# Semaphore counts and cross-engine waits around the output store, the FFN PSUM banks and the shared `zl`/`fo` buffer

A Trainium2 kernel in raw Bass, reviewed for correctness before it was run.

## The reference

~~~python
import numpy as np
import jax
import jax.numpy as jnp
def _softmax(x, axis=-1):
    return jax.nn.softmax(x, axis=axis)
def _gelu(x):
    return jax.nn.gelu(x, approximate=True)
def _silu(x):
    return jax.nn.silu(x)
def _sigmoid(x):
    return jax.nn.sigmoid(x)
def _layernorm(x, axis=-1, eps=1e-05):
    m = jnp.mean(x, axis=axis, keepdims=True)
    v = jnp.var(x, axis=axis, keepdims=True)
    return (x - m) / jnp.sqrt(v + eps)
def _scatter_add(tgt, idx, src, axis=0):
    return tgt.at[idx].add(src)
def _segment_sum(src, seg, n):
    return jax.ops.segment_sum(src, seg, n)
kernel_name = 'mk_adaln_d1_jaxref_r8_264d21'
def setup_inputs(seed: int=0):
    np.random.seed(seed)
    _w = jnp.asarray
    def _L0_attn_setup():
        import jax, jax.numpy as jnp
        import numpy as np
        D, STATE, CONV = (128, 16, 4)
        B_, L_ = (8, 256)
        def _ssm_forward(x, conv_w, conv_b, Wd, bd, Wb, Wc, log_a, Wg, bg, Wo, bo):
            b, l, d = x.shape
            xt = jnp.transpose(x, (0, 2, 1))
            xc = jax.lax.conv_general_dilated(xt, conv_w, window_strides=(1,), padding=[(CONV - 1, 0)], feature_group_count=d, dimension_numbers=('NCH', 'OIH', 'NCH'))
            xc = jnp.transpose(xc + conv_b[None, :, None], (0, 2, 1))
            xc = jax.nn.silu(xc)
            delta = jax.nn.softplus(jnp.einsum('bld,ed->ble', xc, Wd) + bd)
            Bm = jnp.einsum('bld,nd->bln', xc, Wb)
            Cm = jnp.einsum('bld,nd->bln', xc, Wc)
            A = -jnp.exp(log_a)
            def step(h, inputs):
                dt, bt, ct, xt_ = inputs
                decay = jnp.exp(A[None] * dt[:, :, None])
                inp = dt[:, :, None] * xt_[:, :, None] * bt[:, None, :]
                h = decay * h + inp
                y = jnp.einsum('bdn,bn->bd', h, ct)
                return (h, y)
            h0 = jnp.zeros((b, d, STATE), dtype=x.dtype)
            seq = (jnp.moveaxis(delta, 1, 0), jnp.moveaxis(Bm, 1, 0), jnp.moveaxis(Cm, 1, 0), jnp.moveaxis(xc, 1, 0))
            _, ys = jax.lax.scan(step, h0, seq)
            y = jnp.moveaxis(ys, 0, 1)
            gate = jax.nn.sigmoid(jnp.einsum('bld,ed->ble', x, Wg) + bg)
            return jnp.einsum('bld,ed->ble', y * gate, Wo) + bo
        key = jax.random.key(seed)
        ks = jax.random.split(key, 12)
        s = 0.02
        return {'x': jax.random.normal(ks[0], (B_, L_, D), dtype=jnp.float32), 'conv_w': jax.random.normal(ks[1], (D, 1, CONV), dtype=jnp.float32) * s, 'conv_b': jnp.zeros((D,), dtype=jnp.float32), 'Wd': jax.random.normal(ks[2], (D, D), dtype=jnp.float32) * s, 'bd': jnp.zeros((D,), dtype=jnp.float32), 'Wb': jax.random.normal(ks[3], (STATE, D), dtype=jnp.float32) * s, 'Wc': jax.random.normal(ks[4], (STATE, D), dtype=jnp.float32) * s, 'log_a': jnp.log(jnp.tile(jnp.linspace(1.0, STATE, STATE, dtype=jnp.float32), (D, 1))), 'Wg': jax.random.normal(ks[5], (D, D), dtype=jnp.float32) * s, 'bg': jnp.zeros((D,), dtype=jnp.float32), 'Wo': jax.random.normal(ks[6], (D, D), dtype=jnp.float32) * s, 'bo': jnp.zeros((D,), dtype=jnp.float32)}
    _L0_attn_in = _L0_attn_setup()
    def _L0_ffn_setup():
        import jax, jax.numpy as jnp
        import numpy as np
        NUM_EXPERTS = 8
        TOP_K = 2
        key = jax.random.key(seed)
        ks = jax.random.split(key, 5)
        B, L, E, H, N = (2, 256, 128, 256, NUM_EXPERTS)
        return {'x': jax.random.normal(ks[0], (B, L, E), dtype=jnp.float32), 'gate_kernel': jax.random.normal(ks[1], (E, N), dtype=jnp.float32) / np.sqrt(E), 'w0_kernel': jax.random.normal(ks[2], (N, E, H), dtype=jnp.float32) / np.sqrt(E), 'w1_kernel': jax.random.normal(ks[3], (N, E, H), dtype=jnp.float32) / np.sqrt(E), 'wo_kernel': jax.random.normal(ks[4], (N, H, E), dtype=jnp.float32) / np.sqrt(H)}
    _L0_ffn_in = _L0_ffn_setup()
    _L0_c = _w((lambda *s: np.random.randn(*s).astype(np.float32) * 0.05)(1, 128))
    _L0_wmod = _w((lambda *s: np.random.randn(*s).astype(np.float32) * 0.05)(128, 6 * 128) * 128 ** (-0.5))
    _d = {'L0_attn_x': _L0_attn_in['x'], 'L0_attn_conv_w': _L0_attn_in['conv_w'], 'L0_attn_conv_b': _L0_attn_in['conv_b'], 'L0_attn_Wd': _L0_attn_in['Wd'], 'L0_attn_bd': _L0_attn_in['bd'], 'L0_attn_Wb': _L0_attn_in['Wb'], 'L0_attn_Wc': _L0_attn_in['Wc'], 'L0_attn_log_a': _L0_attn_in['log_a'], 'L0_attn_Wg': _L0_attn_in['Wg'], 'L0_attn_bg': _L0_attn_in['bg'], 'L0_attn_Wo': _L0_attn_in['Wo'], 'L0_attn_bo': _L0_attn_in['bo'], 'L0_ffn_gate_kernel': _L0_ffn_in['gate_kernel'], 'L0_ffn_w0_kernel': _L0_ffn_in['w0_kernel'], 'L0_ffn_w1_kernel': _L0_ffn_in['w1_kernel'], 'L0_ffn_wo_kernel': _L0_ffn_in['wo_kernel'], 'L0_c': _L0_c, 'L0_wmod': _L0_wmod}
    _x0 = _d['L0_attn_x']
    _d['L0_attn_x'] = jax.random.normal(jax.random.fold_in(jax.random.key(seed), 1), (1, 2048, 128), dtype=_x0.dtype)
    del _x0
    return _d
def reference(L0_attn_x, L0_attn_conv_w, L0_attn_conv_b, L0_attn_Wd, L0_attn_bd, L0_attn_Wb, L0_attn_Wc, L0_attn_log_a, L0_attn_Wg, L0_attn_bg, L0_attn_Wo, L0_attn_bo, L0_ffn_gate_kernel, L0_ffn_w0_kernel, L0_ffn_w1_kernel, L0_ffn_wo_kernel, L0_c, L0_wmod):
    def _L0_attn_ref(x, conv_w, conv_b, Wd, bd, Wb, Wc, log_a, Wg, bg, Wo, bo):
        import jax, jax.numpy as jnp
        import numpy as np
        D, STATE, CONV = (128, 16, 4)
        B_, L_ = (8, 256)
        def _ssm_forward(x, conv_w, conv_b, Wd, bd, Wb, Wc, log_a, Wg, bg, Wo, bo):
            b, l, d = x.shape
            xt = jnp.transpose(x, (0, 2, 1))
            xc = jax.lax.conv_general_dilated(xt, conv_w, window_strides=(1,), padding=[(CONV - 1, 0)], feature_group_count=d, dimension_numbers=('NCH', 'OIH', 'NCH'))
            xc = jnp.transpose(xc + conv_b[None, :, None], (0, 2, 1))
            xc = jax.nn.silu(xc)
            delta = jax.nn.softplus(jnp.einsum('bld,ed->ble', xc, Wd) + bd)
            Bm = jnp.einsum('bld,nd->bln', xc, Wb)
            Cm = jnp.einsum('bld,nd->bln', xc, Wc)
            A = -jnp.exp(log_a)
            def step(h, inputs):
                dt, bt, ct, xt_ = inputs
                decay = jnp.exp(A[None] * dt[:, :, None])
                inp = dt[:, :, None] * xt_[:, :, None] * bt[:, None, :]
                h = decay * h + inp
                y = jnp.einsum('bdn,bn->bd', h, ct)
                return (h, y)
            h0 = jnp.zeros((b, d, STATE), dtype=x.dtype)
            seq = (jnp.moveaxis(delta, 1, 0), jnp.moveaxis(Bm, 1, 0), jnp.moveaxis(Cm, 1, 0), jnp.moveaxis(xc, 1, 0))
            _, ys = jax.lax.scan(step, h0, seq)
            y = jnp.moveaxis(ys, 0, 1)
            gate = jax.nn.sigmoid(jnp.einsum('bld,ed->ble', x, Wg) + bg)
            return jnp.einsum('bld,ed->ble', y * gate, Wo) + bo
        return _ssm_forward(x, conv_w, conv_b, Wd, bd, Wb, Wc, log_a, Wg, bg, Wo, bo)
    def _L0_ffn_ref(x, gate_kernel, w0_kernel, w1_kernel, wo_kernel):
        import jax, jax.numpy as jnp
        import numpy as np
        NUM_EXPERTS = 8
        TOP_K = 2
        B, L, E = x.shape
        gate_logits = jnp.einsum('ble,en->bln', x, gate_kernel)
        top_k_weights, top_k_indices = jax.lax.top_k(gate_logits, TOP_K)
        softmax_probs = jax.nn.softmax(top_k_weights.astype(jnp.float32), axis=-1)
        weights = jnp.zeros_like(gate_logits)
        b_idx = jnp.arange(B)[:, None, None]
        l_idx = jnp.arange(L)[:, None]
        weights = weights.at[b_idx, l_idx, top_k_indices].set(softmax_probs)
        layer_w0 = jnp.einsum('ble,neh->blnh', x, w0_kernel)
        layer_w1 = jnp.einsum('ble,neh->blnh', x, w1_kernel)
        layer_mult = jax.nn.silu(layer_w0) * layer_w1
        intermediate = jnp.einsum('blnh,nhe->blne', layer_mult, wo_kernel)
        output = jnp.einsum('blne,bln->ble', intermediate, weights)
        return output
    x = L0_attn_x
    mod = (_silu(L0_c) @ L0_wmod).reshape(L0_c.shape[0], 6, 1, -1)
    sa, ca, ga, sb, cb, gb = (mod[:, 0], mod[:, 1], mod[:, 2], mod[:, 3], mod[:, 4], mod[:, 5])
    ga = (2 * (ga >= 0) - 1) * jnp.maximum(jnp.abs(ga), 0.25)
    gb = (2 * (gb >= 0) - 1) * jnp.maximum(jnp.abs(gb), 0.25)
    h = _layernorm(x, axis=-1) * (1 + ca) + sa
    x = x + ga * _L0_attn_ref(h, L0_attn_conv_w, L0_attn_conv_b, L0_attn_Wd, L0_attn_bd, L0_attn_Wb, L0_attn_Wc, L0_attn_log_a, L0_attn_Wg, L0_attn_bg, L0_attn_Wo, L0_attn_bo)
    h = _layernorm(x, axis=-1) * (1 + cb) + sb
    x = x + gb * _L0_ffn_ref(h, L0_ffn_gate_kernel, L0_ffn_w0_kernel, L0_ffn_w1_kernel, L0_ffn_wo_kernel)
    return x
_drawn_inputs = setup_inputs
def setup_inputs(seed=0):
    import zlib
    import numpy as np
    out = dict(_drawn_inputs(seed))
    spreads = {'L0_attn_conv_b': (0.0, 0.8),
     'L0_attn_bd': (0.0, 0.8),
     'L0_attn_bg': (0.0, 0.8),
     'L0_attn_bo': (0.0, 0.278)}
    factors = {'L0_attn_conv_w': 8.0,
     'L0_attn_Wd': 8.0,
     'L0_attn_Wb': 8.0,
     'L0_attn_Wc': 8.0,
     'L0_attn_log_a': 8.0,
     'L0_attn_Wg': 8.0,
     'L0_attn_Wo': 8.0}
    for name, (base, spread) in spreads.items():
        noise = np.random.default_rng([zlib.crc32(name.encode()), seed]).standard_normal(out[name].shape)
        drawn = base * np.exp(spread * noise) if base else spread * noise
        out[name] = jnp.asarray(drawn.astype(out[name].dtype))
    for name, factor in factors.items():
        out[name] = (out[name] * factor).astype(out[name].dtype)
    return out
~~~

## The kernel before

This version passed the check below.

~~~python
from contextlib import ExitStack
import concourse.bass as bass
from concourse import mybir
ALU = mybir.AluOpType
ACT = mybir.ActivationFunctionType
F32 = mybir.dt.float32
F32R = mybir.dt.float32r
U32 = mybir.dt.uint32
P = 128
TC = 512
JT = TC // P
D = 128
NS = 16
GC = P // NS
NG = D // GC
NE = 8
H = 256
NH = NE * H // P
HE = H // P
TAPS = 4
PAD = TAPS - 1
EPS = 1e-5
GATE_MIN = 0.25
ND = 12
QB = 4
C_CONVW, C_CONVB, C_BD, C_BG, C_BO, C_C = 0, 4, 5, 6, 7, 8
C_ROUTE, C_LOGA, C_WB, C_WC = 9, 17, 33, 49
N_SMALL = 65
M_WD, M_WG, M_WO, M_MOD = 0, 128, 256, 384
N_DENSE = 384 + 6 * 128
K_ID, K_FOLD, K_SUM, K_EXP, K_IOTA = 0, 128, 192, 320, 328
N_CONST = 336
GROUPS = [(k % QB) * (NG // QB) + k // QB for k in range(NG)]
def schedule():
    order = []
    ups = scans = downs = sums = 0
    def scan():
        nonlocal scans, sums
        order.append(("scan", scans))
        scans += 1
        if scans % QB == 2 and scans > QB:
            order.append(("sum", sums))
            sums += 1
    def up():
        nonlocal ups, downs
        order.append(("up", ups))
        ups += 1
        if ups > 2:
            order.append(("down", downs))
            downs += 1
    order.append(("decay", 0))
    for k in range(1, NG):
        order.append(("decay", k))
        if k % 2 == 1:
            scan()
    while ups < NH or scans < NG:
        if ups < NH:
            up()
        if ups < NH:
            up()
        if scans < NG:
            scan()
    while downs < NH:
        order.append(("down", downs))
        downs += 1
    while sums < NG // QB:
        order.append(("sum", sums))
        sums += 1
    return order
ORDER = schedule()
def program(nc, x_in, small_in, dense_in, const_in, w0_in, w1_in, wo_in, out):
    tokens = x_in.shape[1] * P // D
    NC = tokens // TC
    with ExitStack() as ctx:
        def sb(name, shape, dt=F32):
            return ctx.enter_context(nc.sbuf_tensor(name, shape, dt))
        def sem(name):
            return ctx.enter_context(nc.semaphore(name))
        x = sb("x", [P, NC * TC])
        small = sb("small", [P, N_SMALL])
        dense = sb("dense", [P, N_DENSE])
        const = sb("const", [P, N_CONST])
        hT = sb("hT", [P, PAD + NC * TC])
        xcT = sb("xcT", [P, NC * TC])
        gateT = sb("gateT", [P, NC * TC])
        decay = sb("decay", [P, ND, TC])
        w_raw = decay[:, 0:8, :].rearrange("p a t -> p (a t)")
        w0_hi = sb("w0_hi", [P, NE * H], F32R)
        w0_lo = sb("w0_lo", [P, NE * H], F32R)
        w1_hi = sb("w1_hi", [P, NE * H], F32R)
        w1_lo = sb("w1_lo", [P, NE * H], F32R)
        wo = sb("wo", [P, NH, D])
        pick = sb("pick", [P, 8, P], F32R)
        expert_pick = sb("expert_pick", [2 * NE, NE, P], F32R)
        wb_rep = sb("wb_rep", [P, P])
        wc_rep = sb("wc_rep", [P, P])
        wo_g = sb("wo_g", [P, P])
        wo_gT = sb("wo_gT", [P, P])
        bo_row = sb("bo_row", [1, P])
        ones = sb("ones", [1, P])
        cvec = sb("cvec", [P, 32])
        neg_a = sb("neg_a", [P, NG])
        state = sb("state", [P, NG])
        stats = sb("stats", [P, NC * JT, 6])
        mv = sb("mv", [P, NC * JT, 2])
        mv2 = sb("mv2", [P, JT, 2])
        veps = sb("veps", [P, NC * JT])
        veps2 = sb("veps2", [P, JT])
        rstd = sb("rstd", [P, NC * JT])
        rstd2 = sb("rstd2", [P, JT])
        mhalf = sb("mhalf", [P, NC * JT])
        xn = sb("xn", [P, JT, P])
        zz = sb("zz", [P, 3, TC])
        z, za, ze = zz[:, 0, :], zz[:, 1, :], zz[:, 2, :]
        acc, th = zz[:, 0:2, :], zz[:, 2, :]
        zu = sb("zu", [P, TC])
        zl = sb("zl", [P, TC])
        delta = sb("delta", [P, TC])
        dx = sb("dx", [P, TC])
        delta_r = sb("delta_r", [P, 2, TC], F32R)
        dx_r = sb("dx_r", [P, 2, TC], F32R)
        bb = sb("bb", [P, TC])
        cb = sb("cb", [P, TC])
        h = sb("h", [P, QB, TC])
        hc = sb("hc", [P, 2 * QB, TC])
        yg = sb("yg", [P, TC])
        h2 = sb("h2", [P, TC])
        h2_hi = sb("h2_hi", [P, TC], F32R)
        h2_lo = sb("h2_lo", [P, TC], F32R)
        lg = sb("lg", [P, JT, NE])
        top = sb("top", [P, JT, 8])
        topi = sb("topi", [P, JT, 8], U32)
        gt = sb("gt", [P, 8, JT, NE])
        wr = sb("wr", [P, JT, 2 * NE])
        wr_hi = sb("wr_hi", [P, JT, NE], F32R)
        wrT = sb("wrT", [2 * NE, TC], F32R)
        wbc = sb("wbc", [P, NE, TC])
        act_u = hT[:, 0:2 * TC].rearrange("p (a t) -> p a t", a=2)
        mul_u = hT[:, 2 * TC:4 * TC].rearrange("p (a t) -> p a t", a=2)
        mw = sb("mw", [P, 4, TC])
        fo = zl
        res = sb("res", [P, TC])
        def bank(name):
            return ctx.enter_context(nc.psum_tensor(name, [P, TC], F32))
        p_dec = [bank("p_dec0"), bank("p_dec1")]
        p_inp = [bank("p_inp0"), bank("p_inp1")]
        p_y = bank("p_y")
        p_up = [bank("p_up0"), bank("p_up1")]
        p_out = bank("p_out")
        ident = const[:, K_ID:K_ID + P]
        wdT = dense[:, M_WD:M_WD + P]
        wgT = dense[:, M_WG:M_WG + P]
        wo_attn = dense[:, M_WO:M_WO + P]
        sa, one_ca, sb_, one_cb = (cvec[:, i:i + 1] for i in range(4))
        ga, gb = cvec[:, 4:5], cvec[:, 5:6]
        half_bg = cvec[:, 20:21]
        silu_c = cvec[:, 21:22]
        bo_g = cvec[:, 22:23]
        names = """const_in small_in dense_in x_in w_in wo_in
            dve_set act_set pe_set pool_set w_hi w_lo mod_ready
            stat1 aggr1 eps1 rstd1 xn1 xn1_t h_ready conv_step acc_ready xc_ready
            gatez_ready th_ready gate_ready
            z_ready b_ready c_ready zb za ze zu zl zt delta_ready d_hi d_lo dx_done dx_hi dx_lo bb_ready cb_ready
            dec_ready decayed inp_ready mixed scanned carried hc_ready summed yg_ready
            attn_ready x2_ready stat2 aggr2 eps2 rstd2_ready xn2 xn2_t h2_ready h2_hi_ready h2_lo_ready
            lg_ready lg_copied top_ready topi_ready route_diff route_exp route_step wr_ready wrT_ready wrT_copied
            wbc_ready wbc_copied gate_up lin_up silued multiplied weighted down_done
            fo_ready foT_ready res_ready out_done""".split()
        s = {n: sem("s_" + n) for n in names}
        def wait(eng, name, c, per, k):
            if k < 0:
                return
            v = c * per + k
            if not isinstance(v, int) or v > 0:
                eng.wait_ge(s[name], v)
        def chunk(t, c, off=0, n=TC):
            if isinstance(c, int):
                return t[:, c * TC + off:c * TC + off + n]
            return t[:, bass.ds(c * TC + off, n)]
        block = ctx.enter_context(nc.Block())
        @block.sync
        def _(sp):
            sp.dma_start(small[:], small_in).then_inc(s["small_in"], 16)
            sp.dma_start(x[:], x_in).then_inc(s["x_in"], 16)
            sp.dma_start(const[:], const_in).then_inc(s["const_in"], 16)
            sp.dma_start(dense[:], dense_in).then_inc(s["dense_in"], 16)
            sp.dma_start(w_raw[:, 0:NE * H], w0_in).then_inc(s["w_in"], 16)
            sp.dma_start(w_raw[:, NE * H:2 * NE * H], w1_in).then_inc(s["w_in"], 16)
            sp.dma_start(wo[:].rearrange("p a e -> p (a e)"), wo_in).then_inc(s["wo_in"], 16)
            def store(c):
                wait(sp, "res_ready", c, 1, 1)
                src = res[:]
                sp.dma_start(chunk(out, c), src).then_inc(s["out_done"], 16)
            with sp.Fori(0, NC) as c:
                store(c)
            sp.wait_ge(s["out_done"], 16 * NC)
        @block.scalar
        def _(act):
            act.wait_ge(s["small_in"], 16)
            nc.scalar.activation(silu_c, small[:, C_C:C_C + 1], ACT.Silu).then_inc(s["act_set"], 1)
            nc.scalar.activation(neg_a[:], small[:, C_LOGA:C_LOGA + NG], ACT.Exp).then_inc(s["act_set"], 1)
            act.wait_ge(s["act_set"], 2)
            nc.scalar.mul(neg_a[:], neg_a[:], -1.0).then_inc(s["act_set"], 1)
            act.wait_ge(s["w_in"], 32)
            nc.scalar.copy(w0_hi[:], w_raw[:, 0:NE * H]).then_inc(s["w_hi"], 1)
            nc.scalar.copy(w1_hi[:], w_raw[:, NE * H:2 * NE * H]).then_inc(s["w_hi"], 1)
            act.wait_ge(s["mod_ready"], 1)
            with act.Fori(0, NC) as c:
                wait(act, "xn1_t", c, 1, 1)
                nc.scalar.activation(chunk(hT, c, PAD), p_dec[0][:], ACT.Identity, bias=sa,
                                     scale=one_ca).then_inc(s["h_ready"], 1)
                wait(act, "gatez_ready", c, 1, 1)
                nc.scalar.activation(th, p_dec[1][:], ACT.Tanh, bias=half_bg,
                                     scale=0.5).then_inc(s["th_ready"], 1)
                wait(act, "acc_ready", c, 1, 1)
                nc.scalar.activation(chunk(xcT, c), acc[:, 0, :], ACT.Silu,
                                     bias=small[:, C_CONVB:C_CONVB + 1]).then_inc(s["xc_ready"], 1)
                wait(act, "gate_ready", c, 1, 1)
            def step(c, scan, ffn):
                f = c - 1
                if scan:
                    wait(act, "b_ready", c, 1, 1)
                    wait(act, "mixed", c, NG, 0)
                    nc.scalar.copy(bb[:], p_inp[1][:]).then_inc(s["bb_ready"], 1)
                    wait(act, "c_ready", c, 1, 1)
                    wait(act, "hc_ready", c, NG, 0)
                    nc.scalar.copy(cb[:], p_dec[1][:]).then_inc(s["cb_ready"], 1)
                    wait(act, "za", c, 1, 1)
                    nc.scalar.activation(ze, za, ACT.Exp, scale=-1.0).then_inc(s["ze"], 1)
                    wait(act, "zu", c, 1, 1)
                    wait(act, "foT_ready", f, 1, 0)
                    nc.scalar.activation(zl[:], zu[:], ACT.Ln).then_inc(s["zl"], 1)
                    wait(act, "delta_ready", c, 1, 1)
                    nc.scalar.copy(delta_r[0:64, 0, :], delta[0:64, :]).then_inc(s["d_hi"], 1)
                    nc.scalar.copy(delta_r[64:128, 1, :], delta[64:128, :]).then_inc(s["d_hi"], 1)
                    wait(act, "dx_done", c, 1, 1)
                    wait(act, "inp_ready", c, NG, 0)
                    nc.scalar.copy(dx_r[0:64, 0, :], dx[0:64, :]).then_inc(s["dx_hi"], 1)
                    nc.scalar.copy(dx_r[64:128, 1, :], dx[64:128, :]).then_inc(s["dx_hi"], 1)
                if ffn:
                    wait(act, "xn2_t", f, 1, 1)
                    nc.scalar.activation(h2[:], p_up[1][:], ACT.Identity, bias=sb_,
                                         scale=one_cb).then_inc(s["h2_ready"], 1)
                    wait(act, "h2_ready", f, 1, 1)
                    nc.scalar.copy(h2_hi[:], h2[:]).then_inc(s["h2_hi_ready"], 1)
                    wait(act, "route_diff", f, 1, 1)
                    nc.scalar.activation(gt[:, 0, :, 1:2], gt[:, 0, :, 0:1], ACT.Exp,
                                         scale=-1.0).then_inc(s["route_exp"], 1)
                    wait(act, "wrT_ready", f, 1, 1)
                    nc.scalar.copy(wrT[:], p_up[0][0:2 * NE, :]).then_inc(s["wrT_copied"], 1)
                    for n in range(NE):
                        wait(act, "wbc_ready", f, NE, n + 1)
                        nc.scalar.copy(wbc[:, n, :], p_up[(n + 1) % 2][:]).then_inc(s["wbc_copied"], 1)
                for kind, k in ORDER:
                    if kind == "decay" and scan:
                        wait(act, "dec_ready", c, NG, k + 1)
                        wait(act, "scanned", c, NG, k + 1 - ND)
                        nc.scalar.activation(decay[:, k % ND, :], p_dec[k % 2][:], ACT.Exp,
                                             scale=neg_a[:, GROUPS[k]:GROUPS[k] + 1]).then_inc(s["decayed"], 1)
                    if kind == "up" and ffn:
                        wait(act, "gate_up", f, NH, k + 1)
                        wait(act, "multiplied", f, NH, k - 1)
                        nc.scalar.activation(act_u[:, k % 2, :], p_up[0][:], ACT.Silu).then_inc(s["silued"], 1)
                if ffn:
                    wait(act, "down_done", f, NH, NH)
                    nc.scalar.activation(fo[:], p_out[:], ACT.Identity, scale=gb).then_inc(s["fo_ready"], 1)
            act.wait_ge(s["w_lo"], 2)
            step(0, True, False)
            with act.Fori(1, NC) as c:
                step(c, True, True)
            step(NC, False, True)
        @block.vector
        def _(dve):
            n_set = 0
            def setup(ins):
                nonlocal n_set
                n_set += 1
                ins.then_inc(s["dve_set"], 1)
            def settle():
                dve.wait_ge(s["dve_set"], n_set)
            setup(dve.memset(state[:], 0.0))
            setup(dve.memset(hT[:, 0:PAD], 0.0))
            setup(dve.memset(ones[:], 1.0))
            dve.wait_ge(s["small_in"], 16)
            setup(dve.tensor_scalar(half_bg, small[:, C_BG:C_BG + 1], 0.5, None, ALU.mult))
            for rep, col in ((wb_rep, C_WB), (wc_rep, C_WC)):
                src = small[:, col:col + NS].rearrange("p (n i) -> p n i", i=1).to_broadcast([P, NS, GC])
                setup(dve.tensor_copy(rep[:].rearrange("p (n i) -> p n i", i=GC), src))
            dve.wait_ge(s["x_in"], 16)
            for m in range(NC * JT):
                dve.bn_stats(stats[:, m, :], x[:, m * P:(m + 1) * P]).then_inc(s["stat1"], 1)
            for m in range(NC * JT):
                dve.wait_ge(s["stat1"], m + 1)
                dve.bn_aggr(mv[:, m, :], stats[:, m, :]).then_inc(s["aggr1"], 1)
            dve.wait_ge(s["aggr1"], NC * JT)
            dve.tensor_scalar(veps[:], mv[:, :, 1], EPS, None, ALU.add).then_inc(s["eps1"], 1)
            dve.wait_ge(s["const_in"], 16)
            for g in range(8):
                src = const[:, K_FOLD + g * GC:K_FOLD + (g + 1) * GC].rearrange(
                    "p (n i) -> p n i", n=1).to_broadcast([P, NS, GC])
                setup(dve.tensor_copy(pick[:, g, :].rearrange("p (n i) -> p n i", i=GC), src))
            setup(dve.tensor_copy(expert_pick[:], const[0:2 * NE, K_EXP:K_EXP + NE].rearrange(
                "p (n i) -> p n i", i=1).to_broadcast([2 * NE, NE, P])))
            dve.wait_ge(s["pe_set"], 1)
            setup(dve.tensor_copy(cvec[:, 0:6], p_out[:, 0:6]))
            settle()
            setup(dve.tensor_scalar(cvec[:, 1:4:2], cvec[:, 1:4:2], 1.0, None, ALU.add))
            setup(dve.tensor_scalar(cvec[:, 8:10], cvec[:, 4:6], 0.0, 2.0, ALU.is_ge, ALU.mult))
            setup(dve.scalar_tensor_tensor(cvec[:, 10:12], cvec[:, 4:6], -1.0, cvec[:, 4:6], ALU.mult, ALU.max))
            settle()
            setup(dve.tensor_scalar(cvec[:, 12:14], cvec[:, 10:12], GATE_MIN, None, ALU.max))
            settle()
            setup(dve.scalar_tensor_tensor(cvec[:, 4:6], cvec[:, 8:10], -1.0, cvec[:, 12:14], ALU.add, ALU.mult))
            settle()
            setup(dve.tensor_scalar(wo_g[:], wo_attn, ga, None, ALU.mult))
            setup(dve.tensor_scalar(bo_g, small[:, C_BO:C_BO + 1], ga, None, ALU.mult))
            settle()
            dve.nop().then_inc(s["mod_ready"], 1)
            dve.wait_ge(s["pe_set"], 2)
            setup(dve.tensor_copy(wo_gT[:], p_y[:, 0:P]))
            setup(dve.tensor_copy(bo_row[:], p_y[0:1, P:2 * P]))
            dve.wait_ge(s["rstd1"], 1)
            with dve.Fori(0, NC) as c:
                wait(dve, "xn1_t", c, 1, 0)
                for j in range(JT):
                    m = bass.ds(c * JT + j, 1)
                    dve.tensor_scalar(xn[:, j, :], chunk(x, c, j * P, P),
                                      mv[:, m, 0], rstd[:, m],
                                      ALU.subtract, ALU.mult).then_inc(s["xn1"], 1)
                wait(dve, "h_ready", c, 1, 1)
                dve.tensor_scalar(acc[:, 0, :], chunk(hT, c), small[:, C_CONVW:C_CONVW + 1], None,
                                  ALU.mult).then_inc(s["conv_step"], 1)
                for k in range(1, TAPS):
                    wait(dve, "conv_step", c, TAPS - 1, k)
                    dve.scalar_tensor_tensor(acc[:, (k + 0) % 2, :] if k < TAPS - 1 else acc[:, 0, :],
                                             chunk(hT, c, k), small[:, C_CONVW + k:C_CONVW + k + 1],
                                             acc[:, (k + 1) % 2, :] if k < TAPS - 1 else acc[:, 0, :],
                                             ALU.mult, ALU.add).then_inc(
                        s["conv_step"] if k < TAPS - 1 else s["acc_ready"], 1)
                wait(dve, "th_ready", c, 1, 1)
                dve.tensor_scalar(chunk(gateT, c), th, 0.5, 0.5, ALU.mult, ALU.add).then_inc(s["gate_ready"], 1)
            def hold(name, c, per, k):
                wait(dve, name, c, per, k)
                dve.tensor_copy(cvec[:, 30:31], cvec[:, 0:1])
            def step(c, scan, ffn):
                f = c - 1
                if scan:
                    wait(dve, "z_ready", c, 1, 1)
                    dve.tensor_scalar(z, p_inp[0][:], small[:, C_BD:C_BD + 1], None,
                                      ALU.add).then_inc(s["zb"], 1)
                    wait(dve, "zb", c, 1, 1)
                    dve.scalar_tensor_tensor(za, z, -1.0, z, ALU.mult, ALU.max).then_inc(s["za"], 1)
                if ffn:
                    wait(dve, "attn_ready", f, 1, 1)
                    dve.tensor_tensor(chunk(x, f), chunk(x, f), p_up[0][:], ALU.add).then_inc(s["x2_ready"], 1)
                    hold("x2_ready", f, 1, 1)
                    for j in range(JT):
                        dve.bn_stats(stats[:, j, :], chunk(x, f, j * P, P)).then_inc(s["stat2"], 1)
                    hold("stat2", f, JT, JT)
                    for j in range(JT):
                        dve.bn_aggr(mv2[:, j, :], stats[:, j, :]).then_inc(s["aggr2"], 1)
                    wait(dve, "aggr2", f, JT, JT)
                    dve.tensor_scalar(veps2[:], mv2[:, :, 1], EPS, None, ALU.add).then_inc(s["eps2"], 1)
                if scan:
                    wait(dve, "ze", c, 1, 1)
                    dve.tensor_scalar(zu[:], ze, 1.0, None, ALU.add).then_inc(s["zu"], 1)
                    wait(dve, "zu", c, 1, 1)
                    dve.scalar_tensor_tensor(za, zu[:], -1.0, ze, ALU.add, ALU.subtract).then_inc(s["zt"], 1)
                    wait(dve, "zt", c, 2, 1)
                    dve.scalar_tensor_tensor(z, z, 0.0, za, ALU.max, ALU.subtract).then_inc(s["zt"], 1)
                if ffn:
                    wait(dve, "rstd2_ready", f, 1, 1)
                    for j in range(JT):
                        dve.tensor_scalar(xn[:, j, :], chunk(x, f, j * P, P), mv2[:, j, 0:1], rstd2[:, j:j + 1],
                                          ALU.subtract, ALU.mult).then_inc(s["xn2"], 1)
                if scan:
                    wait(dve, "zl", c, 1, 1)
                    wait(dve, "zt", c, 2, 2)
                    dve.tensor_tensor(delta[:], z, zl[:], ALU.add).then_inc(s["delta_ready"], 1)
                    wait(dve, "delta_ready", c, 1, 1)
                    dve.tensor_tensor(dx[:], delta[:], chunk(xcT, c), ALU.mult).then_inc(s["dx_done"], 1)
                    for name, full, parts, hi in (("d_lo", delta, delta_r, "d_hi"), ("dx_lo", dx, dx_r, "dx_hi")):
                        wait(dve, hi, c, 2, 1)
                        dve.tensor_tensor(parts[64:128, 0, :], full[0:64, :], parts[0:64, 0, :].bitcast(F32),
                                          ALU.subtract).then_inc(s[name], 1)
                        wait(dve, hi, c, 2, 2)
                        dve.tensor_tensor(parts[0:64, 1, :], full[64:128, :], parts[64:128, 1, :].bitcast(F32),
                                          ALU.subtract).then_inc(s[name], 1)
                if ffn:
                    wait(dve, "h2_hi_ready", f, 1, 1)
                    dve.tensor_tensor(h2_lo[:], h2[:], h2_hi[:].bitcast(F32), ALU.subtract).then_inc(s["h2_lo_ready"], 1)
                    wait(dve, "lg_ready", f, 1, 1)
                    dve.tensor_copy(lg[:], p_up[0][:, 0:JT * NE].rearrange("p (j n) -> p j n", n=NE)
                                    ).then_inc(s["lg_copied"], 1)
                    hold("lg_copied", f, 1, 1)
                    for j in range(JT):
                        dve.max(top[:, j, :], lg[:, j, :]).then_inc(s["top_ready"], 1)
                    wait(dve, "top_ready", f, JT, JT)
                    dve.tensor_tensor(gt[:, 0, :, 0:1], top[:, :, 0:1], top[:, :, 1:2],
                                      ALU.subtract).then_inc(s["route_diff"], 1)
                    for j in range(JT):
                        dve.max_index(topi[:, j, :], top[:, j, :], lg[:, j, :]).then_inc(s["topi_ready"], 1)
                    wait(dve, "topi_ready", f, JT, JT)
                    R = 9
                    r = 0
                    def link(ins):
                        nonlocal r
                        r += 1
                        ins.then_inc(s["route_step"], 1)
                        wait(dve, "route_step", f, R, r)
                    link(dve.tensor_copy(gt[:, 1, :, 0:2], topi[:, :, 0:2]))
                    iota = const[:, K_IOTA:K_IOTA + NE].rearrange("p (j n) -> p j n", j=1).to_broadcast([P, JT, NE])
                    for i in range(2):
                        link(dve.tensor_tensor(gt[:, 2 + i], iota, gt[:, 1, :, i:i + 1].to_broadcast([P, JT, NE]),
                                               ALU.is_equal))
                    wait(dve, "route_exp", f, 1, 1)
                    link(dve.tensor_scalar(gt[:, 0, :, 2:3], gt[:, 0, :, 1:2], 1.0, None, ALU.add))
                    link(dve.reciprocal(gt[:, 0, :, 3:4], gt[:, 0, :, 2:3]))
                    link(dve.tensor_tensor(gt[:, 0, :, 4:5], gt[:, 0, :, 1:2], gt[:, 0, :, 3:4], ALU.mult))
                    for i in range(2):
                        link(dve.tensor_tensor(gt[:, 4 + i], gt[:, 2 + i],
                                               gt[:, 0, :, 3 + i:4 + i].to_broadcast([P, JT, NE]), ALU.mult))
                    link(dve.tensor_tensor(gt[:, 6], gt[:, 4], gt[:, 5], ALU.add))
                    dve.tensor_copy(wr_hi[:], gt[:, 6]).then_inc(s["wr_ready"], 1)
                    wait(dve, "wr_ready", f, 3, 1)
                    dve.tensor_copy(wr[:, :, 0:NE], wr_hi[:].bitcast(F32)).then_inc(s["wr_ready"], 1)
                    dve.tensor_tensor(wr[:, :, NE:2 * NE], gt[:, 6], wr_hi[:].bitcast(F32),
                                      ALU.subtract).then_inc(s["wr_ready"], 1)
                for kind, k in ORDER:
                    if kind == "scan" and scan:
                        wait(dve, "inp_ready", c, NG, k + 1)
                        wait(dve, "bb_ready", c, 1, 1)
                        dve.tensor_tensor(p_inp[k % 2][:], p_inp[k % 2][:], bb[:], ALU.mult).then_inc(s["mixed"], 1)
                        wait(dve, "mixed", c, NG, k + 1)
                        wait(dve, "decayed", c, NG, k + 1)
                        wait(dve, "carried", c, NG, 0)
                        wait(dve, "hc_ready", c, NG, k - QB + 1)
                        dve.tensor_tensor_scan(h[:, k % QB, :], decay[:, k % ND, :], p_inp[k % 2][:], state[:, k:k + 1],
                                               ALU.mult, ALU.add).then_inc(s["scanned"], 1)
                        wait(dve, "scanned", c, NG, k + 1)
                        dve.tensor_copy(state[:, k:k + 1], h[:, k % QB, TC - 1:TC]).then_inc(s["carried"], 1)
                    if kind == "up" and ffn:
                        wait(dve, "lin_up", f, NH, k + 1)
                        wait(dve, "silued", f, NH, k + 1)
                        wait(dve, "weighted", f, NH, k - 1)
                        dve.tensor_tensor(mul_u[:, k % 2, :], act_u[:, k % 2, :], p_up[1][:],
                                          ALU.mult).then_inc(s["multiplied"], 1)
                if scan:
                    wait(dve, "summed", c, NG // QB, NG // QB)
                    dve.tensor_tensor(yg[:], p_y[:], chunk(gateT, c), ALU.mult).then_inc(s["yg_ready"], 1)
                if ffn:
                    wait(dve, "foT_ready", f, 1, 1)
                    wait(dve, "out_done", f, 16, 0)
                    dve.tensor_tensor(res[:], chunk(x, f), p_up[0][:], ALU.add).then_inc(s["res_ready"], 1)
            step(0, True, False)
            with dve.Fori(1, NC) as c:
                step(c, True, True)
            step(NC, False, True)
        @block.gpsimd
        def _(pool):
            pool.memset(mhalf[:], -0.5).then_inc(s["pool_set"], 1)
            pool.wait_ge(s["eps1"], 1)
            pool.wait_ge(s["pool_set"], 1)
            pool.tensor_tensor(rstd[:], veps[:], mhalf[:], ALU.pow).then_inc(s["rstd1"], 1)
            for i, (hi, lo) in enumerate(((w0_hi, w0_lo), (w1_hi, w1_lo))):
                pool.wait_ge(s["w_hi"], i + 1)
                pool.tensor_tensor(lo[:], w_raw[:, i * NE * H:(i + 1) * NE * H], hi[:].bitcast(F32),
                                   ALU.subtract).then_inc(s["w_lo"], 1)
            def step(c, scan, ffn):
                f = c - 1
                if ffn:
                    wait(pool, "eps2", f, 1, 1)
                    pool.tensor_tensor(rstd2[:], veps2[:], mhalf[:, 0:JT], ALU.pow).then_inc(s["rstd2_ready"], 1)
                for kind, k in ORDER:
                    if kind == "scan" and scan:
                        wait(pool, "scanned", c, NG, k + 1)
                        wait(pool, "cb_ready", c, 1, 1)
                        wait(pool, "summed", c, NG // QB, k // QB - 1)
                        pool.tensor_tensor(hc[:, k % (2 * QB), :], h[:, k % QB, :], cb[:],
                                           ALU.mult).then_inc(s["hc_ready"], 1)
                    if kind == "up" and ffn:
                        wait(pool, "multiplied", f, NH, k + 1)
                        wait(pool, "wbc_copied", f, NE, NE)
                        wait(pool, "down_done", f, NH, k - 3)
                        pool.tensor_tensor(mw[:, k % 4, :], mul_u[:, k % 2, :], wbc[:, k // HE, :],
                                           ALU.mult).then_inc(s["weighted"], 1)
            step(0, True, False)
            with pool.Fori(1, NC) as c:
                step(c, True, True)
            step(NC, False, True)
        @block.tensor
        def _(pe):
            pe.wait_ge(s["dense_in"], 16)
            pe.wait_ge(s["act_set"], 1)
            for col, part in enumerate((0, 1, 3, 4, 2, 5)):
                ins = pe.matmul(p_out[:, col:col + 1], dense[:, M_MOD + part * D:M_MOD + (part + 1) * D], silu_c,
                                start=True, stop=True)
            ins.then_inc(s["pe_set"], 1)
            pe.wait_ge(s["mod_ready"], 1)
            pe.transpose(p_y[:, 0:P], wo_g[:], ident)
            pe.matmul(p_y[0:1, P:2 * P], bo_g, ident, start=True, stop=True).then_inc(s["pe_set"], 1)
            with pe.Fori(0, NC) as c:
                wait(pe, "h_ready", c, 1, 0)
                wait(pe, "xn1", c, JT, JT)
                for j in range(JT):
                    ins = pe.transpose(p_dec[0][:, j * P:(j + 1) * P], xn[:, j, :], ident)
                ins.then_inc(s["xn1_t"], 1)
                wait(pe, "th_ready", c, 1, 0)
                wait(pe, "h_ready", c, 1, 1)
                pe.matmul(p_dec[1][:], wgT, chunk(hT, c, PAD), start=True, stop=True).then_inc(s["gatez_ready"], 1)
            def split_product(out_bank, hi, lo, q, done):
                cols = slice(q * P, (q + 1) * P)
                pe.matmul(out_bank[:], hi[:, cols], h2_hi[:], start=True, stop=False)
                pe.matmul(out_bank[:], hi[:, cols], h2_lo[:], start=False, stop=False)
                pe.matmul(out_bank[:], lo[:, cols], h2_hi[:], start=False, stop=True).then_inc(s[done], 1)
            def step(c, scan, ffn):
                f = c - 1
                if scan:
                    wait(pe, "xc_ready", c, 0, NC)
                    wait(pe, "scanned", c, NG, 0)
                    pe.matmul(p_inp[0][:], wdT, chunk(xcT, c), start=True, stop=True).then_inc(s["z_ready"], 1)
                    pe.matmul(p_inp[1][:], wb_rep[:], chunk(xcT, c), start=True, stop=True).then_inc(s["b_ready"], 1)
                    wait(pe, "decayed", c, NG, 0)
                    pe.matmul(p_dec[1][:], wc_rep[:], chunk(xcT, c), start=True, stop=True).then_inc(s["c_ready"], 1)
                if ffn:
                    wait(pe, "yg_ready", f, 1, 1)
                    wait(pe, "res_ready", f, 1, 0)
                    pe.matmul(p_up[0][:], ones[:], bo_row[:].rearrange("p (j e) -> p j e", j=1).to_broadcast([1, JT, P]),
                              start=True, stop=True, skip_group_check=True)
                    for j in range(JT):
                        ins = pe.matmul(p_up[0][:, j * P:(j + 1) * P], yg[:, j * P:(j + 1) * P], wo_gT[:],
                                        start=False, stop=True, skip_group_check=True)
                    ins.then_inc(s["attn_ready"], 1)
                    wait(pe, "xn2", f, JT, JT)
                    wait(pe, "multiplied", f, NH, 0)
                    for j in range(JT):
                        ins = pe.transpose(p_up[1][:, j * P:(j + 1) * P], xn[:, j, :], ident)
                    ins.then_inc(s["xn2_t"], 1)
                    wait(pe, "h2_ready", f, 1, 1)
                    wait(pe, "x2_ready", f, 1, 1)
                    for j in range(JT):
                        ins = pe.matmul(p_up[0][:, j * NE:(j + 1) * NE], h2[:, j * P:(j + 1) * P],
                                        small[:, C_ROUTE:C_ROUTE + NE], start=True, stop=True)
                    ins.then_inc(s["lg_ready"], 1)
                    wait(pe, "wr_ready", f, 3, 3)
                    for j in range(JT):
                        ins = pe.transpose(p_up[0][0:2 * NE, j * P:(j + 1) * P], wr[:, j, :], ident)
                    ins.then_inc(s["wrT_ready"], 1)
                    wait(pe, "wrT_copied", f, 1, 1)
                    for n in range(NE):
                        if n >= 2:
                            wait(pe, "wbc_copied", f, NE, n - 1)
                        pe.matmul(p_up[(n + 1) % 2][:], expert_pick[:, n, :], wrT[:], start=True,
                                  stop=True).then_inc(s["wbc_ready"], 1)
                for kind, k in ORDER:
                    if scan and kind == "decay":
                        g = GROUPS[k]
                        wait(pe, "d_lo", c, 2, 1 + g // 8)
                        if k == 1:
                            wait(pe, "cb_ready", c, 1, 1)
                        wait(pe, "decayed", c, NG, k - 1)
                        pe.matmul(p_dec[k % 2][:], pick[:, g % 8, :], delta_r[:, g // 8, :], start=True,
                                  stop=True).then_inc(s["dec_ready"], 1)
                    if scan and kind == "scan":
                        g = GROUPS[k]
                        wait(pe, "dx_lo", c, 2, 1 + g // 8)
                        if k == 0:
                            wait(pe, "zb", c, 1, 1)
                        if k == 1:
                            wait(pe, "bb_ready", c, 1, 1)
                        wait(pe, "scanned", c, NG, k - 1)
                        pe.matmul(p_inp[k % 2][:], pick[:, g % 8, :], dx_r[:, g // 8, :], start=True,
                                  stop=True).then_inc(s["inp_ready"], 1)
                    if scan and kind == "sum":
                        wait(pe, "hc_ready", c, NG, QB * (k + 1))
                        if k == 0:
                            wait(pe, "yg_ready", c, 1, 0)
                        for i in range(QB):
                            ins = pe.matmul(p_y[32 * i:32 * (i + 1), :],
                                            const[:, K_SUM + 32 * k:K_SUM + 32 * (k + 1)],
                                            hc[:, (QB * k + i) % (2 * QB), :], start=(k == 0), stop=(k == NG // QB - 1),
                                            tile_position=(0, 32 * i))
                        ins.then_inc(s["summed"], 1)
                    if ffn and kind == "up":
                        if k == 0:
                            wait(pe, "h2_lo_ready", f, 1, 1)
                            wait(pe, "wbc_copied", f, NE, NE)
                        wait(pe, "silued", f, NH, k)
                        split_product(p_up[0], w0_hi, w0_lo, k, "gate_up")
                        wait(pe, "multiplied", f, NH, k)
                        split_product(p_up[1], w1_hi, w1_lo, k, "lin_up")
                    if ffn and kind == "down":
                        wait(pe, "weighted", f, NH, k + 1)
                        if k == 0:
                            wait(pe, "fo_ready", f, 1, 0)
                        pe.matmul(p_out[:], wo[:, k, :], mw[:, k % 4, :], start=(k == 0),
                                  stop=(k == NH - 1)).then_inc(s["down_done"], 1)
                if ffn:
                    wait(pe, "fo_ready", f, 1, 1)
                    wait(pe, "silued", f, NH, NH)
                    for j in range(JT):
                        ins = pe.matmul(p_up[0][:, j * P:(j + 1) * P], fo[:, j * P:(j + 1) * P], ident,
                                        is_transpose=True, start=True, stop=True)
                    ins.then_inc(s["foT_ready"], 1)
            pe.wait_ge(s["const_in"], 16)
            pe.wait_ge(s["wo_in"], 16)
            pe.wait_ge(s["w_lo"], 2)
            step(0, True, False)
            with pe.Fori(1, NC) as c:
                step(c, True, True)
            step(NC, False, True)
def kernel(L0_attn_x, L0_attn_conv_w, L0_attn_conv_b, L0_attn_Wd, L0_attn_bd, L0_attn_Wb, L0_attn_Wc,
           L0_attn_log_a, L0_attn_Wg, L0_attn_bg, L0_attn_Wo, L0_attn_bo, L0_ffn_gate_kernel,
           L0_ffn_w0_kernel, L0_ffn_w1_kernel, L0_ffn_wo_kernel, L0_c, L0_wmod):
    import numpy as np
    import concourse.bacc as bacc
    from concourse.bass_utils import run_bass_kernel_spmd
    def col(a):
        return np.asarray(a).reshape(D, -1)
    xa = np.asarray(L0_attn_x)
    n_tiles = xa.shape[1] // P
    loga = np.asarray(L0_attn_log_a).reshape(NG, GC, NS).transpose(2, 1, 0).reshape(P, NG)
    small = np.concatenate([col(L0_attn_conv_w), col(L0_attn_conv_b), col(L0_attn_bd), col(L0_attn_bg),
                            col(L0_attn_bo), col(L0_c), np.asarray(L0_ffn_gate_kernel), loga,
                            np.asarray(L0_attn_Wb).T, np.asarray(L0_attn_Wc).T], axis=1)
    dense = np.concatenate([np.asarray(L0_attn_Wd).T, np.asarray(L0_attn_Wg).T, np.asarray(L0_attn_Wo),
                            np.asarray(L0_wmod)], axis=1)
    const = np.zeros((P, N_CONST), np.float32)
    for p in range(P):
        const[p, K_ID + p] = 1.0
        const[p, K_FOLD + p % 64] = 1.0
        for q in range(4):
            const[p, K_SUM + 32 * q + GC * q + p % GC] = 1.0
        if p < 2 * NE:
            const[p, K_EXP + p % NE] = 1.0
        const[p, K_IOTA:K_IOTA + NE] = range(NE)
    arrays = {
        "x": xa.reshape(n_tiles, P, D).transpose(1, 0, 2).reshape(P, n_tiles * D),
        "small": small,
        "dense": dense,
        "const": const,
        "w0": np.asarray(L0_ffn_w0_kernel).transpose(1, 0, 2).reshape(D, NE * H),
        "w1": np.asarray(L0_ffn_w1_kernel).transpose(1, 0, 2).reshape(D, NE * H),
        "wo": np.asarray(L0_ffn_wo_kernel).reshape(NH, P, D).transpose(1, 0, 2).reshape(P, NH * D),
    }
    arrays = {k: np.ascontiguousarray(a) for k, a in arrays.items()}
    nc = bacc.Bacc("TRN2", target_bir_lowering=False, num_devices=1)
    args = [nc.dram_tensor(f"in_{k}", a.shape, F32, kind="ExternalInput").ap() for k, a in arrays.items()]
    args.append(nc.dram_tensor("out_tokens", (P, n_tiles * D), F32, kind="ExternalOutput").ap())
    program(nc, *args)
    r = run_bass_kernel_spmd(nc, [{f"in_{k}": a for k, a in arrays.items()}], core_ids=[0])
    got = r.results[0]["out_tokens"]
    return got.reshape(P, n_tiles, D).transpose(1, 0, 2).reshape(xa.shape)
~~~

## The change

The change gives the output path one credit up front: Vector raises `res_ready` by 1 and `out_done` by 16 before any work, and every wait on these two semaphores moves up by the same amount. Waits on the previous trip's count that could be zero on the first FFN trip then become ordinary positive waits. Other waits of that kind, on `foT_ready`, `multiplied`, `silued` and `fo_ready`, are dropped because a wait already on the path gives the same order. The arithmetic is unchanged.

~~~diff
--- before.py
+++ after.py
@@ -187,14 +187,14 @@
             sp.dma_start(w_raw[:, 0:NE * H], w0_in).then_inc(s["w_in"], 16)
             sp.dma_start(w_raw[:, NE * H:2 * NE * H], w1_in).then_inc(s["w_in"], 16)
             sp.dma_start(wo[:].rearrange("p a e -> p (a e)"), wo_in).then_inc(s["wo_in"], 16)
             def store(c):
-                wait(sp, "res_ready", c, 1, 1)
+                wait(sp, "res_ready", c, 1, 2)
                 src = res[:]
                 sp.dma_start(chunk(out, c), src).then_inc(s["out_done"], 16)
             with sp.Fori(0, NC) as c:
                 store(c)
-            sp.wait_ge(s["out_done"], 16 * NC)
+            sp.wait_ge(s["out_done"], 16 * (NC + 1))
         @block.scalar
         def _(act):
             act.wait_ge(s["small_in"], 16)
             nc.scalar.activation(silu_c, small[:, C_C:C_C + 1], ACT.Silu).then_inc(s["act_set"], 1)
@@ -227,9 +227,8 @@
                     nc.scalar.copy(cb[:], p_dec[1][:]).then_inc(s["cb_ready"], 1)
                     wait(act, "za", c, 1, 1)
                     nc.scalar.activation(ze, za, ACT.Exp, scale=-1.0).then_inc(s["ze"], 1)
                     wait(act, "zu", c, 1, 1)
-                    wait(act, "foT_ready", f, 1, 0)
                     nc.scalar.activation(zl[:], zu[:], ACT.Ln).then_inc(s["zl"], 1)
                     wait(act, "delta_ready", c, 1, 1)
                     nc.scalar.copy(delta_r[0:64, 0, :], delta[0:64, :]).then_inc(s["d_hi"], 1)
                     nc.scalar.copy(delta_r[64:128, 1, :], delta[64:128, :]).then_inc(s["d_hi"], 1)
@@ -277,8 +276,10 @@
                 n_set += 1
                 ins.then_inc(s["dve_set"], 1)
             def settle():
                 dve.wait_ge(s["dve_set"], n_set)
+            dve.nop().then_inc(s["res_ready"], 1)
+            dve.nop().then_inc(s["out_done"], 16)
             setup(dve.memset(state[:], 0.0))
             setup(dve.memset(hT[:, 0:PAD], 0.0))
             setup(dve.memset(ones[:], 1.0))
             dve.wait_ge(s["small_in"], 16)
@@ -449,9 +450,9 @@
                     wait(dve, "summed", c, NG // QB, NG // QB)
                     dve.tensor_tensor(yg[:], p_y[:], chunk(gateT, c), ALU.mult).then_inc(s["yg_ready"], 1)
                 if ffn:
                     wait(dve, "foT_ready", f, 1, 1)
-                    wait(dve, "out_done", f, 16, 0)
+                    wait(dve, "out_done", f, 16, 16)
                     dve.tensor_tensor(res[:], chunk(x, f), p_up[0][:], ALU.add).then_inc(s["res_ready"], 1)
             step(0, True, False)
             with dve.Fori(1, NC) as c:
                 step(c, True, True)
@@ -523,17 +524,16 @@
                     wait(pe, "decayed", c, NG, 0)
                     pe.matmul(p_dec[1][:], wc_rep[:], chunk(xcT, c), start=True, stop=True).then_inc(s["c_ready"], 1)
                 if ffn:
                     wait(pe, "yg_ready", f, 1, 1)
-                    wait(pe, "res_ready", f, 1, 0)
+                    wait(pe, "res_ready", f, 1, 1)
                     pe.matmul(p_up[0][:], ones[:], bo_row[:].rearrange("p (j e) -> p j e", j=1).to_broadcast([1, JT, P]),
                               start=True, stop=True, skip_group_check=True)
                     for j in range(JT):
                         ins = pe.matmul(p_up[0][:, j * P:(j + 1) * P], yg[:, j * P:(j + 1) * P], wo_gT[:],
                                         start=False, stop=True, skip_group_check=True)
                     ins.then_inc(s["attn_ready"], 1)
                     wait(pe, "xn2", f, JT, JT)
-                    wait(pe, "multiplied", f, NH, 0)
                     for j in range(JT):
                         ins = pe.transpose(p_up[1][:, j * P:(j + 1) * P], xn[:, j, :], ident)
                     ins.then_inc(s["xn2_t"], 1)
                     wait(pe, "h2_ready", f, 1, 1)
@@ -584,16 +584,16 @@
                     if ffn and kind == "up":
                         if k == 0:
                             wait(pe, "h2_lo_ready", f, 1, 1)
                             wait(pe, "wbc_copied", f, NE, NE)
-                        wait(pe, "silued", f, NH, k)
+                        if k > 0:
+                            wait(pe, "silued", f, NH, k)
                         split_product(p_up[0], w0_hi, w0_lo, k, "gate_up")
-                        wait(pe, "multiplied", f, NH, k)
+                        if k > 0:
+                            wait(pe, "multiplied", f, NH, k)
                         split_product(p_up[1], w1_hi, w1_lo, k, "lin_up")
                     if ffn and kind == "down":
                         wait(pe, "weighted", f, NH, k + 1)
-                        if k == 0:
-                            wait(pe, "fo_ready", f, 1, 0)
                         pe.matmul(p_out[:], wo[:, k, :], mw[:, k % 4, :], start=(k == 0),
                                   stop=(k == NH - 1)).then_inc(s["down_done"], 1)
                 if ffn:
                     wait(pe, "fo_ready", f, 1, 1)
~~~

## The check

The check is the build for the chip, then a run in the instruction-level simulator with its race detector on. The run must end, and the outputs must be finite and agree with the reference within bounds. The ways it can end:

A. it passes
B. a data race: two accesses to the same memory (SBUF, PSUM or DRAM) that nothing orders, a PSUM bank conflict among them
C. a semaphore race: a wait that different increments can meet, or an increment or clear that is not ordered with a wait and can change what the wait sees
D. deadlock or hang: instructions wait on each other for ever, whether the build finds the cycle, the simulator stops, or the run times out
E. NaN or inf turns up in an output or on the way
F. wrong values: finite, but they differ from the reference by more than the check allows
G. a read of memory that was never written or still holds another tile's data, or an access out of bounds
H. the build refuses the kernel: no space, an operand or instruction that the hardware rules do not allow, or a check of the builder such as low-precision accumulation
I. the chip stops the program with an error

## The review, before the run

NC = 2048 / 512 = 4, so there are four stores and four FFN passes, f = 0..3.

**`res_ready` counts.** Vector adds 1 at `dve.nop().then_inc(s["res_ready"], 1)` and 1 per result, so the final value is 5.
- Store c waits for c+2: 2, 3, 4, 5. Value c+2 is reached exactly when result c is written.
- TensorE waits for f+1, which means results 0..f-1 have been read out of `p_up[0]`. This is the old condition shifted by one, and f=0 is met by the nop.
- Only Vector increments this semaphore, in program order.

**`out_done` counts.** The nop gives 16 and four DMAs give 64, matching the final `16 * (NC + 1)` = 80.
- Before writing `res`, Vector waits for 16f+16. At f=0 that is the nop alone. At f=1 it is 32, the nop plus store 0.
- Store c starts only after result c, and result c+1 waits for store c. At most one DMA is in flight on this semaphore, so partial increments of two DMAs cannot add up to a false pass.
- The nop precedes every DMA increment: Vector program order, then `res_ready`, then the Sync wait, then the DMA. No wait can be met by a different set of increments.

**`zl`/`fo`, wait removed on Scalar.** TensorE reads `fo` in the closing transposes of a step, and Scalar overwrites `zl` in the next.
- Vector ends step c-1 with `wait(dve, "foT_ready", f, 1, 1)`, which is the value c-1. It then produces `zu` in step c.
- Scalar still has `wait(act, "zu", c, 1, 1)` directly before the `Ln`. The chain is transposes, `foT_ready`, Vector, `zu`, Scalar.
- Step 0 has no earlier `fo`.

**`p_up[1]`, `multiplied` wait removed before the `xn2` transposes and at up k=0.** The last earlier reader from the previous step is Vector's multiply k=15.
- Pool's `weighted` k waits for `multiplied` k+1, and TensorE's down k waits for `weighted` k+1. All 16 downs run before the step ends, so TensorE already has the order.
- `xn2` also comes from Vector after those multiplies.
- Within the step, `h2_ready` and `wbc_copied` at NE cover Scalar's reads before up k=0.

**`p_up[0]`, `silued` wait removed at k=0.** TensorE ended the previous step with `wait(pe, "silued", f, NH, NH)`, the same number. Vector's later read is covered by `res_ready`, and Scalar's `wrT` and `wbc` reads by `wrT_copied` and `wbc_copied`.

**`p_out`, `fo_ready` wait removed at down k=0.** TensorE waited for `fo_ready` at f+1 before the previous step's closing transposes, which equals the dropped value. For f=0 the only earlier reader is the `cvec` copy, which precedes `mod_ready`.

**Waits that never existed at k=0.** None leans on a removed line.
- `mw` slots 0..2 are safe through `wbc_copied`, which Scalar raises after its earlier `down_done` wait.
- `act_u` is safe through that same `down_done` wait.
- `mul_u` is safe through Vector's `foT_ready` wait.

**Deadlock.** The first-trip waits on `out_done` ≥ 16 and `res_ready` ≥ 1 are met by nops that wait for nothing. Removing waits adds no cycle.

**Numerics, shapes, uninitialised reads.** No operand, index, dtype or formula changes.

**Least trust.** `dve.nop().then_inc(s["out_done"], 16)` deserves the least. A compute queue adds 16 to a semaphore that DMAs also raise. The Trainium skill (DMA: Bandwidth & Descriptors) advises a dedicated DMA semaphore that is zero at first use; here it holds 16. The order is sound and waits stay multiples of 16, but a builder or detector rule against mixed sources or an engine increment above 1 would bite here. A nop increment does not signal completion of earlier engine work that its engine has not waited for or drained, but these nops come first and publish no data.

Chances: A 79%, B 6%, C 5%, D 2%, E 0.5%, F 1%, G 0.5%, H 5%, I 1%.

Forecast: A

## The result

The version passed the check.

## Which parts matter

Each of these was run through the same check:

- the change without its part at lines 196 to 231 (from `sp.wait_ge(s["out_done"], 16 * NC)`) of the kernel before: failed with a semaphore race ("SemaphoreRace: The program ends on core 0 but no engine of the core is ordered after these semaphore increments. Wait for each on core 0 before the program ends (a plain Pool drain also waits for Pool's own DMAs): /   semaphore $184 s_out_done: SP (I-71) (incremented it to 80)")
- the change without its part at lines 453 to 527 (from `wait(dve, "out_done", f, 16, 0)`) of the kernel before: failed with a data race ("PsumBankConflict: PSUM bank conflict (core 0): DVE READ(p_up0) and the earlier PE WRITE(p_up0) both use PSUM bank 5, partitions 0-31, and nothing orders them: the earlier instruction is PE instruction #275 and engine DVE is only synchronized with PE instructions through #271. Two engines may not access one 2048-byte PSUM bank within the same 32-partition quadrant at the same time, reads included and whether or not their bytes overlap (here partitions 0-127 on PE and 0-127 on DVE): the bank is one single-ported RAM per partition and the hardware does not ")
- the change without its part at lines 588 to 595 (from `wait(pe, "silued", f, NH, k)`) of the kernel before: passed the check

## Why

The version adds one early credit to `res_ready` and `out_done`, so every wait on those two semaphores has to rise by the same amount. It also drops waits that other lines already imply. Two left-out runs test the first point and one bears on part of the second.

**End of program.** `out_done` ends at 16 from the nop plus 4 × 16 from the stores, which is 80. `sp.wait_ge(s["out_done"], 16 * (NC + 1))` waits for 80.

With lines 196 to 231 left as before, the wait is 64. The nop and three stores meet it, so the fourth store is not waited for. The tool reports that increment: "SP (I-71) (incremented it to 80)". That run also kept the `foT_ready` wait on Scalar, which the message does not mention.

**`p_up[0]` between steps.** `wait(pe, "res_ready", f, 1, 1)` holds the bias matmul of pass f until results 0..f-1 have been read out of the bank.

With lines 453 to 527 left as before, TensorE at f=1 waits for 1, which the nop alone supplies. `yg_ready` does not help, because Vector raises it in step 1 before it adds `p_up[0]` into `res`.

The instruction numbers agree when PE matmuls and transposes are counted from 1 over all trips:
- Setup has 8, the first loop has 4 × 5 = 20, and step 0 has 3 + 16 + 16 + 16 = 51. That makes 79.
- Step 1 has 3 for scan inputs, 5 + 4 + 4 + 4 + 8 for attention and routing, 48 for decay, scan and sum, 96 for up, 16 for down and 4 for the closing transposes. That is 192, so the last transpose is #271.
- Step 2 starts with z, B and C, #272 to #274, and #275 is the bias matmul into `p_up[0]`.

The report says Vector is synchronized with PE through #271 while PE #275 writes the bank. Vector's read is therefore the `res` addition of f=0, ordered after the transposes by `foT_ready` but not against the next bias.

**`res` itself.** The same left-out part holds `wait(dve, "out_done", f, 16, 16)`. The old value at f=1 would be 16, again met by the nop while store 0 may still read `res`. The run stopped at the bank conflict, so this second hazard was not shown.

**Dropped waits.** With lines 588 to 595 left as before, the run passed, and it passes without them too, so the waits at k=0 there are redundant. The lines that carry the order are:
- `silued`: the previous step's `wait(pe, "silued", f, NH, NH)`.
- `multiplied`: Pool's `weighted` chain, on which all 16 downs wait.
- `fo_ready`: the previous step's wait before its closing transposes.

For `zl`/`fo`, Vector's `foT_ready` wait at the end of a step precedes the next `zu`, and Scalar waits for `zu` right before the `Ln`.

**Not run.** The shifted store wait `wait(sp, "res_ready", c, 1, 2)`, the two nops, and the removed `multiplied` wait before the `xn2` transposes were not left out one by one. By the code, store 0 waiting for 1 would be released by the nop before `res` is written. Without the `res_ready` nop, TensorE at f=0 would stop before `attn_ready` is raised, and Vector, further on, would wait for it for ever.

## On a chip

The pass leaves open whether a chip treats a Vector `nop` that adds 16 to a semaphore also raised by DMAs as the simulator does. The Trainium skill (DMA: Bandwidth & Descriptors) says to dedicate a DMA semaphore that must be 0 at first use, and its main page (Trainium Kernel Development and Optimization) gives compute increments as 1, while `out_done` already holds 16 before the first store. No chip run is shown.

## The review in hindsight

The forecast of A was right. The deciding step was counting the shifted semaphores by value: 2, 3, 4, 5 for the stores, f+1 for TensorE, 16f+16 for Vector and 80 at the end. The two failing left-out runs hit two of those counts: the final 80, and TensorE's f+1, described as "results 0..f-1 have been read out of `p_up[0]`".

The other half was giving each dropped wait a replacement chain. For the waits in the up and down branches, the run with them restored also passed, which fits the claim that they were redundant. The chains for `foT_ready` and for `multiplied` before the `xn2` transposes rest on the code and on the whole version passing.

The place named for least trust, the nop that adds 16 to `out_done`, was accepted by the build and the detector. The doubt was fair, since it rested on guidance that the code departs from. No real flaw shows in the review.

## What to carry to other kernels

When a semaphore is given an initial credit (for one that DMAs raise, the guidance above asks for 0 at first use), list every wait on it, the final drain included, and move each by the same amount; one wait left at its old value is met one event early. Here that gave an unwaited last store in one run and a PSUM bank conflict between steps in another. Before a wait is dropped, name the earlier wait on the same engine, or the chain through other engines, that already implies its value on every trip.
